# A change to a kernel

A Trainium2 kernel in raw Bass. Each change is traced through the code before it is run; then its result is given, and at the end why.

## The reference

~~~python
import numpy as np
import jax
import jax.numpy as jnp
def _softmax(x, axis=-1):
    return jax.nn.softmax(x, axis=axis)
def _gelu(x):
    return jax.nn.gelu(x, approximate=True)
def _silu(x):
    return jax.nn.silu(x)
def _sigmoid(x):
    return jax.nn.sigmoid(x)
def _layernorm(x, axis=-1, eps=1e-5):
    m = jnp.mean(x, axis=axis, keepdims=True)
    v = jnp.var(x, axis=axis, keepdims=True)
    return (x - m) / jnp.sqrt(v + eps)
def _scatter_add(tgt, idx, src, axis=0):
    return tgt.at[idx].add(src)
def _segment_sum(src, seg, n):
    return jax.ops.segment_sum(src, seg, n)
kernel_name = 'mk_adj_preln_d1_adj_128_10e8f1'
def setup_inputs(seed: int = 0):
    np.random.seed(seed)
    _w = jnp.asarray
    def _rec_inputs():
        import jax
        import jax.numpy as jnp
        _gk = jax.random.key(seed)
        x = -0.000929 + 1 * jax.random.normal(jax.random.fold_in(_gk, 1), (8192, 128), jnp.float32)
        _a = jax.random.bernoulli(jax.random.fold_in(_gk, 2), 0.000488281, (8192, 8192))
        adj = _a.astype(jnp.int32)
        return x, adj
    x, adj = _rec_inputs()
    def _L0_gnn_setup():
        import jax, jax.numpy as jnp
        import numpy as np
        NEG_INF = -9000000000000000.0
        ALPHA = 0.2
        key = jax.random.key(seed)
        k1, k2, k3, k4 = jax.random.split(key, 4)
        N, F_in, F_out = (8192, 128, 128)
        x = jax.random.normal(k1, (N, F_in), dtype=jnp.float32)
        adj = jax.random.randint(k2, (N, N), 0, 2, dtype=jnp.int32)
        W = jax.random.normal(k3, (F_in, F_out), dtype=jnp.float32) * (1.0 / np.sqrt(F_in))
        a = jax.random.normal(k4, (2 * F_out, 1), dtype=jnp.float32) * (1.0 / np.sqrt(2 * F_out))
        return {'x': x, 'adj': adj, 'W': W, 'a': a}
    _L0_gnn_all = _L0_gnn_setup()
    _L0_gnn_in = {k: v for k, v in _L0_gnn_all.items() if k in ('W', 'a', )}
    del _L0_gnn_all
    return {
        "x": x,
        "adj": adj,
        "L0_gnn_W": _L0_gnn_in["W"],
        "L0_gnn_a": _L0_gnn_in["a"],
    }
def reference(x, adj, L0_gnn_W, L0_gnn_a):
    import jax
    import jax.numpy as jnp
    def _L0_gnn_ref(x, adj, W, a):
        import jax, jax.numpy as jnp
        import numpy as np
        NEG_INF = -9000000000000000.0
        ALPHA = 0.2
        h = x @ W
        F_out = h.shape[1]
        a_src = a[:F_out, 0]
        a_dst = a[F_out:, 0]
        s_src = h @ a_src
        s_dst = h @ a_dst
        e = jax.nn.leaky_relu(s_src[:, None] + s_dst[None, :], negative_slope=ALPHA)
        e = jnp.where(adj > 0, e, jnp.float32(NEG_INF))
        attention = jax.nn.softmax(e, axis=1)
        h_prime = attention @ h
        return h_prime
    h = jnp.maximum(_layernorm(x, axis=-1), 0.0)
    x = x + _L0_gnn_ref(h, adj, L0_gnn_W, L0_gnn_a)
    return x
_drawn_inputs = setup_inputs
def setup_inputs(seed=0):
    import zlib
    import numpy as np
    out = dict(_drawn_inputs(seed))
    spreads = {}
    factors = {}
    for name, (base, spread) in spreads.items():
        noise = np.random.default_rng([zlib.crc32(name.encode()), seed]).standard_normal(out[name].shape)
        drawn = base * np.exp(spread * noise) if base else spread * noise
        out[name] = jnp.asarray(drawn.astype(out[name].dtype))
    for name, factor in factors.items():
        out[name] = (out[name] * factor).astype(out[name].dtype)
    return out
~~~

## The kernel

This version passes the check below. Parts that the changes do not touch are left out, as marked.

~~~python
import concourse.bass as bass
from concourse import mybir
from contextlib import ExitStack
P = 128
N = 8192
F = 128
TILES = N // P
QUARTER = TILES // 4
STAT_GROUPS = [(0, 8), (8, 16), (16, 32), (32, 48), (48, 64)]
FOUR = 4
FOURS = TILES // FOUR
BATCH = 2
BATCHES = TILES // BATCH
EARLY_MASKS = (3, 4)
VECTOR_MASKS = {3: (2, 3), 4: (4, 5)}
FIRST_DONE = len(EARLY_MASKS) + sum(len(units) for units in VECTOR_MASKS.values())
BUFS = 4
LOGITS_LAG = 2
SUM_LAG = 3
COUNT_LAG = 1
RECORD_LAG = 2
SUMS_LAG = 4
GROUP_ENDS = (9, 19, 31)
GROUPS = len(GROUP_ENDS)
GROUP_STARTS = (0, 10, 20)
LAST = BATCHES - 1
BY_TILE = (30, 31)
SCALED = (29, 30)
SCALED_BANK = 1
WORD_BANKS = ((6, 7), (0, 4))
BIT_COLS = 512
BITS = N // BIT_COLS
PARTS = 4
UNITS = BATCH * PARTS
PART = N // PARTS
PART_BITS = BITS // PARTS
STORE_RUNS = ((0, 5), (5, 10), (10, 14), (14, 15))
SLOTS = 8
OWN = 6
SHARED = SLOTS - OWN
COLUMNS = 2 * OWN + SHARED
WIDE = 16
ROW = F + 2
S_COL, D_COL = F, F + 1
MORE = WIDE - SLOTS
REC = MORE + 4
REC_S, REC_NODE, REC_ONE = MORE, MORE + 1, MORE + 2
SUMS = F + 2
EPS = 1e-5
ALPHA = 0.2
MASKED = 9e15
EXP_BIAS = 127 * BIT_COLS
MEAN_KEY = EXP_BIAS - 1
MAGIC = 0x5F3759DF
NEWTON_STEPS = 3
SKIP = 100000.0
class Count:
    def __init__(self, sem, credit=0):
        self.sem, self.base, self.n, self.total = sem, credit, 0, credit
    def add(self, ins):
        ins.then_inc(self.sem, 1)
        self.n += 1
        return self.value()
    def value(self):
        return self.base + self.n
    def enter(self, i, per):
        self.total += self.n
        self.base, self.n, self.per = i * per + self.total, 0, per
    def leave(self, times):
        assert self.n == self.per, f"{self.n} signals in the loop's body, not {self.per}"
        self.total += times * self.per
        self.base, self.n = self.total, 0
def gat_kernel(nc, x, adj, W, a, out):
    f32, bf16 = mybir.dt.float32, mybir.dt.bfloat16
    i32, u32 = mybir.dt.int32, mybir.dt.uint32
    ALU, ACT, AX = mybir.AluOpType, mybir.ActivationFunctionType, mybir.AxisListType
    table = nc.dram_tensor("table", (1 + N, ROW), f32).ap()
    mean_place, node_rows = table[0:1, :], table[1:1 + N, :]
    ctx = ExitStack()
    with ctx:
        def sb(name, shape, dt):
            return ctx.enter_context(nc.sbuf_tensor(name, shape, dt))
        def sem(name):
            return ctx.enter_context(nc.semaphore(name))
        adj_buf = sb("adj_buf", [P, UNITS, PART], i32)
        mask_buf = sb("mask_buf", [P, UNITS, PART], bf16)
        gathered = sb("gathered", [P, BUFS, BATCH * SLOTS * ROW], f32)
        g_cols = [gathered[:, buf, :].rearrange("p (k n) -> p k n", n=ROW) for buf in range(BUFS)]
# ... lines 89 to 92 left out
        normed, relu_t = [work[:, 0], work[:, 1]], [work[:, 2], work[:, 3]]
        scaled = work[:, :, :, :].rearrange("p a b f -> p (a b) f")
        e_blk, p_t = normed[0], relu_t[0]
        h_blk = x_all[:, 0:FOUR, :]
        x_row, o_row, d_diag = normed[1][:, 0, :], normed[1][:, 1, :], normed[1][:, 2, :]
        dense_adj = adj_buf[:, 0:UNITS // 2, :].rearrange("p u n -> p (u n)")
        dense_d = adj_buf[:, UNITS // 2:, :].rearrange("p u n -> p (u n)").bitcast(f32)
        dense_e = mask_buf[:, :, :].rearrange("p u n -> p (u n)").bitcast(f32)
# ... lines 101 to 105 left out
        ident = sb("ident", [P, P], f32)
        ones = sb("ones", [P, P], f32)
        ones_b = sb("ones_b", [P, P], bf16)
        before = sb("before", [P, P], bf16)
# ... lines 110 to 137 left out
        both = sb("both", [P, SHARED], f32)
# ... lines 139 to 156 left out
        weight = sb("weight", [P, BATCH, SLOTS], f32)
        weight_s = sb("weight_s", [P, len(SCALED), BATCH, SLOTS], f32)
        r4 = sb("r4", [P, BATCH], f32)
        w_rec = sb("w_rec", [P, REC], f32)
# ... lines 161 to 177 left out
        banks = ctx.enter_context(nc.psum_tensor("banks", [P, 8, 512], f32))
        sums_banks = (5, 1, 5)
        dve_step = sem("dve_step")
        x_loaded = [sem(f"x_loaded{k}") for k in range(len(STAT_GROUPS))]
        w_loaded, iotas, const_made = sem("w_loaded"), sem("iotas"), sem("const_made")
        w_transposed, w_copied, wa_made, w_ready = sem("w_transposed"), sem("w_copied"), sem("wa_made"), sem("w_ready")
        rstd_ready, normed_act, normed_pool, transposed = (
            sem("rstd_ready"), sem("normed_act"), sem("normed_pool"), sem("transposed"))
        relu_ready, projected, rows_ready, sd_ready = sem("relu_ready"), sem("projected"), sem("rows_ready"), sem("sd_ready")
        rows_stored = [sem(f"rows_stored{k}") for k in range(4)]
        r_summed, mean_ready, mean_taken, mean_stored = (
            sem("r_summed"), sem("mean_ready"), sem("mean_taken"), sem("mean_stored"))
        adj_loaded = [sem(f"adj_loaded{k}") for k in range(UNITS // 2)]
        mask_ready, part_packed, words_read = sem("mask_ready"), sem("part_packed"), sem("words_read")
        index_ready = sem("index_ready")
        gathers_done = [sem(f"gathers_done{k}") for k in range(BUFS)]
        end_gathers_done = [sem(f"end_gathers_done{b}") for b in range(BATCH)]
        out_stored = [sem(f"out_stored{g}") for g in range(GROUPS)]
        logits_ready, exp_ready, out_ready = sem("logits_ready"), sem("exp_ready"), sem("out_ready")
        wide_flagged, prefix_ready, one_hot_ready, records_added = (
            sem("wide_flagged"), sem("prefix_ready"), sem("one_hot_ready"), sem("records_added"))
        sums_added, sums_closed = sem("sums_added"), sem("sums_closed")
        records_closed, records_read = sem("records_closed"), sem("records_read")
        w_index_ready, w_gathers, w_logits, w_exp, w_out_ready, w_stored = (
            sem("w_index_ready"), sem("w_gathers"), sem("w_logits"), sem("w_exp"), sem("w_out_ready"), sem("w_stored"))
        weights_ready, row_scaled, row_added = sem("weights_ready"), sem("row_scaled"), sem("row_added")
        unfit_ready, unfit_summed, verdict = sem("unfit_ready"), sem("unfit_summed"), sem("verdict")
        dn_diag, dn_bcast, dn_adj, dn_x, dn_h, dn_out = (
            sem("dn_diag"), sem("dn_bcast"), sem("dn_adj"), sem("dn_x"), sem("dn_h"), sem("dn_out"))
        dn_row, dn_step, dn_sum = sem("dn_row"), sem("dn_step"), sem("dn_sum")
        keys_made, a_loaded = sem("keys_made"), sem("a_loaded")
        dn_max, dn_exp, dn_blk, dn_tr, dn_pt, dn_mm, dn_o = (
            sem("dn_max"), sem("dn_exp"), sem("dn_blk"), sem("dn_tr"), sem("dn_pt"), sem("dn_mm"), sem("dn_o"))
        def rows_of(dram, t, tiles):
            q, c = t // FOUR, t % FOUR
            return dram[q * FOUR * P:(q + 1) * FOUR * P, :].rearrange("(p c) n -> p c n", c=FOUR)[:, c:c + tiles, :]
        def tile_of(buffer, t):
            return buffer[:, bass.ds(t, 1), :].rearrange("p a f -> p (a f)")
        def group_of(i):
            return sum(1 for end in GROUP_ENDS if i > end)
        stores_in = [16 * (sum(1 for lo, _ in STORE_RUNS if group_of(lo * FOUR // BATCH) == g)
                           + (1 + BATCH if end == LAST else 0)) for g, end in enumerate(GROUP_ENDS)]
        def indexed(i, parts=BATCH):
            return i + sum(1 for j in BY_TILE if j < i) + (parts - 1 if i in BY_TILE else 0) + 1
        block = ctx.enter_context(nc.Block())
        @block.sync
        def _(sp):
            for k, (lo, hi) in enumerate(STAT_GROUPS):
                sp.dma_start(x_all[:, lo:hi, :].rearrange("p (q c) f -> p q (c f)", c=FOUR), x[lo * P:hi * P, :].rearrange("(q p c) f -> p q (c f)", p=P, c=FOUR)
                             ).then_inc(x_loaded[k], 16)
            def load_two(i, u):
                source = rows_of(adj, i * BATCH + u // PARTS, 1)[:, 0, u % PARTS * PART:(u % PARTS + 2) * PART]
                sp.dma_start(adj_buf[:, u:u + 2, :].rearrange("p u n -> p (u n)"), source).then_inc(adj_loaded[u // 2], 16)
            def load_batch(i):
                for u in range(0, UNITS, 2):
                    sp.wait_ge(mask_ready, (i - 1) * UNITS + u + 2)
                    load_two(i, u)
            def store_fours(lo, hi, group):
                sp.wait_ge(out_ready, hi * FOUR // BATCH)
                sp.dma_start(out[lo * FOUR * P:hi * FOUR * P, :].rearrange("(q p c) f -> p q (c f)", p=P, c=FOUR),
                             x_all[:, lo * FOUR:hi * FOUR, :].rearrange("p (q c) f -> p q (c f)", c=FOUR)
                             ).then_inc(out_stored[group], 16)
            def store_tiles(t, tiles, ready, group):
                sp.wait_ge(out_ready, ready)
                sp.dma_start(rows_of(out, t, tiles), x_all[:, t:t + tiles, :]).then_inc(out_stored[group], 16)
            for u in range(0, UNITS, 2):
                load_two(0, u)
            for i in range(1, BATCHES):
                load_batch(i)
            for lo, hi in STORE_RUNS:
                store_fours(lo, hi, group_of(lo * FOUR // BATCH))
            store_tiles((LAST - 1) * BATCH, BATCH, LAST, group_of(LAST))
            for b in range(BATCH):
                store_tiles(LAST * BATCH + b, 1, BATCHES + b, group_of(LAST))
            for g in range(GROUPS):
                sp.wait_ge(out_stored[g], stores_in[g])
            sp.wait_ge(w_stored, 16 * GROUPS)
            sp.wait_ge(verdict, 1)
            unfit_nodes = sp.value_load(unfit_n[0:1, 0:1], min_val=0, max_val=N)
            with sp.If(unfit_nodes > 0):
                sp.nop().then_inc(dn_out, 16)
                with sp.Fori(0, TILES) as t:
                    sp.wait_ge(dn_o, t + 1)
                    sp.dma_start(dense_adj, adj[bass.ts(t, P), :]).then_inc(dn_adj, 16)
                    sp.dma_start(x_row, x[bass.ts(t, P), :]).then_inc(dn_x, 16)
                    sp.dma_start(sd_row, node_rows[bass.ts(t, P), S_COL:ROW]).then_inc(dn_x, 16)
                    with sp.Fori(0, TILES // 4) as j:
                        sp.wait_ge(dn_mm, t * (TILES // 4) + j + 1)
                        sp.dma_start(h_blk, node_rows[bass.ts(j, 4 * P), 0:F].rearrange("(b p) f -> p b f", p=P)).then_inc(dn_h, 16)
                    sp.wait_ge(dn_o, t + 2)
                    sp.dma_start(out[bass.ts(t, P), :], o_row).then_inc(dn_out, 16)
                sp.wait_ge(dn_out, 16 * (TILES + 1))
        @block.gpsimd
        def _(pool):
# ... lines 272 to 277 left out
            def normalize(g, par):
                pool.wait_ge(rstd_ready, g + 1)
                if not among_first_two(g):
                    pool.wait_ge(transposed, g - 1)
                for b in (2, 3):
                    t = g * FOUR + b
                    ins = nc.gpsimd.tensor_scalar(normed[par][:, b], x_all[:, t, :], mv_all[:, t, 0:1], rstd[:, t:t + 1],
                                                  ALU.subtract, ALU.mult)
                ins.then_inc(normed_pool, 1)
# ... lines 287 to 296 left out
            def gather(buf, lo, hi, done_sem):
                for k in range(lo, hi):
                    nc.gpsimd.indirect_dma_start(
                        g_cols[buf][:, k, :], None, table, bass.IndirectOffsetOnAxis(index[:, buf, k:k + 1], 0),
                        bounds_check=N, oob_is_err=False).then_inc(done_sem, 16)
            def gather_batch(i):
                buf = i % BUFS
                if i >= BUFS:
                    pool.wait_ge(out_ready, i - BUFS + 1)
                if i == LAST:
                    pool.wait_ge(index_ready, indexed(i, 1))
# ... lines 308 to 311 left out
                elif i in BY_TILE:
# ... lines 313 to 315 left out
                    gather(buf, OWN, COLUMNS, gathers_done[buf])
                else:
                    pool.wait_ge(index_ready, indexed(i))
                    gather(buf, 0, COLUMNS, gathers_done[buf])
            def wide_gather(g):
                pool.wait_ge(w_index_ready, g + 1)
                for k in range(MORE):
                    nc.gpsimd.indirect_dma_start(
                        w_gathered[:, k, :], None, table, bass.IndirectOffsetOnAxis(w_index[:, g, k:k + 1], 0),
                        bounds_check=N, oob_is_err=False).then_inc(w_gathers, 16)
                nc.gpsimd.indirect_dma_start(
                    w_x[:, g, :], None, x, bass.IndirectOffsetOnAxis(w_index[:, g, MORE:MORE + 1], 0),
                    bounds_check=N - 1, oob_is_err=False).then_inc(w_gathers, 16)
            def wide_store(g):
                pool.wait_ge(out_stored[g], stores_in[g])
                pool.wait_ge(w_out_ready, g + 1)
                nc.gpsimd.indirect_dma_start(
                    out, bass.IndirectOffsetOnAxis(w_index[:, g, MORE:MORE + 1], 0), w_x[:, g, :], None,
                    bounds_check=N - 1, oob_is_err=False).then_inc(w_stored, 16)
            for i in range(BATCHES):
                gather_batch(i)
                for g in range(GROUPS - 1):
# ... lines 338 to 343 left out
        def _(act):
# ... lines 345 to 351 left out
            def normalize(g, par):
                act.wait_ge(rstd_ready, g + 1)
                if not among_first_two(g):
                    act.wait_ge(transposed, g - 1)
                for b in (0, 1):
                    t = g * FOUR + b
                    ins = nc.scalar.activation(normed[par][:, b], tile_of(x_all, t), ACT.Identity,
                                               bias=nbias[:, bass.ds(t, 1)], scale=rstd[:, bass.ds(t, 1)])
                ins.then_inc(normed_act, 1)
            def relu_rows(g, par):
                act.wait_ge(transposed, g + 1)
                if not among_first_two(g):
                    act.wait_ge(projected, g - 1)
                nc.scalar.activation(relu_t[par].rearrange("p b f -> p (b f)"), banks[:, par, :], ACT.Relu,
                                     accum_out=r_sums[:, bass.ds(g, 1)]).then_inc(relu_ready, 1)
            def take_rows(g, par):
                act.wait_ge(projected, g + 1)
                nc.scalar.copy(rows_all[:, bass.ds(g * FOUR, FOUR), :].rearrange("p (u w) n -> p u (w n)", u=2),
                               banks[:, 2 + 2 * par:4 + 2 * par, 0:2 * ROW]).then_inc(rows_ready, 1)
            def project(g, par, first=False, last=False):
                if not last:
                    normalize(g + 1, 1 - par)
                relu_rows(g, par)
                if not first:
                    take_rows(g - 1, 1 - par)
            def store_rows(k):
                act.wait_ge(rows_ready, (k + 1) * (FOURS // 4))
                act.dma_start(node_rows[k * QUARTER * P:(k + 1) * QUARTER * P, :].rearrange("(q p c) n -> p q (c n)", p=P, c=FOUR),
                              rows_all[:, k * QUARTER:(k + 1) * QUARTER, :].rearrange("p (q c) n -> p q (c n)", c=FOUR)
                              ).then_inc(rows_stored[k], 16)
            def mask(i, u):
                act.wait_ge(adj_loaded[u // 2], 16 * (i + 1))
                if i > 0:
                    act.wait_ge(part_packed, (i - 1) * UNITS + u + 1)
                nc.scalar.activation(mask_buf[:, u], adj_buf[:, u], ACT.Sign, bias=minus_half[:]).then_inc(mask_ready, 1)
            normalize(0, 0)
            for g in range(FOURS):
                project(g, g % 2, first=(g == 0), last=(g == FOURS - 1))
                if g in EARLY_MASKS:
                    mask(0, EARLY_MASKS.index(g))
                if g in (5, 9, 13):
                    store_rows(g // 4 - 1)
            take_rows(FOURS - 1, 1)
            store_rows(3)
            def softmax(i):
                act.wait_ge(logits_ready, i + 1)
                nc.scalar.activation(prob[:, i % 2], e2[:, i % 2], ACT.Exp).then_inc(exp_ready, 1)
            def softmax_tile(i, b):
                act.wait_ge(logits_ready, i + 1 + b)
                nc.scalar.activation(prob[:, i % 2, b], e2[:, i % 2, b], ACT.Exp).then_inc(exp_ready, 1)
            def wide_softmax(g):
                act.wait_ge(w_logits, g + 1)
                nc.scalar.activation(w_prob[:], w_score[:], ACT.Exp, bias=w_m[:, 0:1]).then_inc(w_exp, 1)
            act.wait_ge(mask_ready, FIRST_DONE)
            for i in range(BATCHES):
                for u in range(FIRST_DONE if i == 0 else 0, UNITS):
                    mask(i, u)
                    if u == 2 and i >= SUM_LAG:
                        softmax(i - SUM_LAG)
                    for g in range(GROUPS - 1):
                        if u == 5 and i == GROUP_ENDS[g] + 7:
                            wide_softmax(g)
                    if u == 6 and i == LAST:
                        softmax(LAST - 2)
            def scale(j):
                act.wait_ge(weights_ready, j + 1)
                for b in range(BATCH):
                    for k in range(SLOTS):
                        n = b * SLOTS + k
                        if j > 0:
                            act.wait_ge(row_added, (j - 1) * BATCH * SLOTS + n + 1)
                        nc.scalar.activation(scaled[:, n], g_view[SCALED[j] % BUFS][b][:, k, 0:F], ACT.Identity,
                                             bias=zeros[:, 0:1], scale=weight_s[:, j, b, k:k + 1]).then_inc(row_scaled, 1)
            scale(0)
            softmax(LAST - 1)
            scale(1)
            for b in range(BATCH):
                softmax_tile(LAST, b)
            wide_softmax(GROUPS - 1)
            act.wait_ge(verdict, 1)
            unfit_nodes = act.value_load(unfit_n[0:1, 0:1], min_val=0, max_val=N)
            with act.If(unfit_nodes > 0):
                act.nop().then_inc(dn_pt, 1)
                with act.Fori(0, TILES) as t:
                    act.wait_ge(dn_max, t + 1)
                    nc.scalar.activation(dense_e, dense_e, ACT.Exp, bias=cols[:, 0:1], accum_out=cols[:, 1:2]
                                         ).then_inc(dn_exp, 1)
                    act.wait_ge(dn_exp, t + 1)
                    with act.Fori(0, TILES // 4) as j:
                        act.wait_ge(dn_tr, t * (TILES // 4) + j + 1)
                        nc.scalar.copy(e_blk, dense_e[:, bass.ds(j * (4 * P), 4 * P)].rearrange("p (b f) -> p b f", b=4)
                                       ).then_inc(dn_blk, 1)
                        act.wait_ge(dn_tr, t * (TILES // 4) + j + 2)
                        act.wait_ge(dn_mm, t * (TILES // 4) + j + 1)
                        nc.scalar.copy(p_t, banks[:, 4, :].rearrange("p (b f) -> p b f", b=4)).then_inc(dn_pt, 1)
        @block.vector
        def _(dve):
            done = Count(dve_step)
            def settled():
                dve.wait_ge(dve_step, done.value())
# ... lines 452 to 461 left out
            dve.wait_ge(iotas, 6)
            v.tensor_scalar(ident[:], diff, 0.0, None, ALU.is_equal)
            v.tensor_scalar(before[:], diff, 0.0, None, ALU.is_gt)
            done.add(v.tensor_copy(column_1[:], column))
# ... lines 466 to 496 left out
            def masks(units):
                for u in units:
                    dve.wait_ge(adj_loaded[u // 2], 16)
                    done.add(v.tensor_scalar(mask_buf[:, u], adj_buf[:, u], 0.0, 2.0, ALU.is_gt, ALU.mult))
                dve.wait_ge(mask_ready, units[0])
                for u in units:
                    settled()
                    v.tensor_scalar(mask_buf[:, u], mask_buf[:, u], 1.0, None, ALU.subtract).then_inc(mask_ready, 1)
# ... lines 505 to 530 left out
            def find_words(i, b):
                bank = banks[:, WORD_BANKS[i % 2][b]]
                dve.wait_ge(part_packed, i * UNITS + PARTS * (b + 1))
                done.add(v.max(words[:, b, 0:8], bank))
                settled()
                v.match_replace(rest[:, b], words[:, b, 0:8], bank, -float(1 << BITS)).then_inc(words_read, 1)
                dve.wait_ge(words_read, i * BATCH + b + 1)
                done.add(v.max(words[:, b, 8:16], rest[:, b]))
                settled()
            def decode(i, lo=0, hi=BATCH, beside=()):
                B, par = slice(lo, hi), i % BUFS
                beside = iter(beside)
# ... lines 543 to 618 left out
                settled()
                for _ in beside:
                    done.add(v.memset(fence[:], 0.0))
                    settled()
            def make_records(i):
                ring = i % BUFS
                if i >= BUFS:
                    dve.wait_ge(records_added, i - BUFS + 1)
                last_two = slice(WIDE - SHARED, WIDE)
                v.tensor_tensor(ninth[:, 1:2], top[:, 1, SLOTS:SLOTS + 1], moved[:, 0:1], ALU.max)
                v.tensor_copy(ninth[:, 0:1], top[:, 0, SLOTS:SLOTS + 1])
                v.tensor_copy(rec[:, ring, 0, 0:MORE], top[:, 0, SLOTS:])
                v.tensor_copy(rec[:, ring, 1, 0:MORE - SHARED], top[:, 1, SLOTS:WIDE - SHARED])
                v.tensor_tensor(rec[:, ring, 1, MORE - SHARED:MORE], top[:, 1, last_two], moved[:], ALU.max)
                v.scalar_tensor_tensor(unfit[:, 4], top[:, 1, last_two], float(EXP_BIAS), both[:], ALU.is_ge, ALU.mult)
                v.tensor_copy(rec[:, ring, :, REC_S], sd_all[:, i * BATCH:(i + 1) * BATCH, 0])
                done.add(v.tensor_scalar(rec[:, ring, :, REC_NODE], node0[:], float(i // 2 * FOUR * P + i % 2 * BATCH), None, ALU.add))
                settled()
                v.tensor_scalar(is_wide[:, ring], ninth[:], float(EXP_BIAS), None, ALU.is_ge).then_inc(wide_flagged, 1)
                done.add(v.tensor_tensor(unfit_all[:], unfit_all[:], unfit[:], ALU.max))
            def place_wide(i):
                par = i % BUFS
                dve.wait_ge(wide_flagged, i + 1)
                dve.wait_ge(prefix_ready, i + 1)
                v.scalar_tensor_tensor(pos[:], banks[:, 2, 0:BATCH], wide_base[:, 0:1], is_wide[:, par], ALU.add, ALU.mult)
                yield
                v.tensor_tensor(wide_base[:], wide_base[:], banks[:, 2, BATCH:BATCH + 1], ALU.add)
                v.tensor_scalar(unfit[:, 3], pos[:], float(P), None, ALU.subtract)
                if i >= BUFS:
                    dve.wait_ge(sums_added, i - BUFS + 1)
                for b in range(BATCH):
                    ins = v.tensor_scalar(one_hot[:, par, b], column_1[:], pos[:, b:b + 1], None, ALU.is_equal)
                ins.then_inc(one_hot_ready, 1)
                yield
                if i in GROUP_ENDS:
                    v.memset(wide_base[:], 1.0)
                    yield
            def logits(i, lo=0, hi=BATCH):
                par, B, two = i % BUFS, slice(lo, hi), i % 2
                if i == LAST:
                    dve.wait_ge(end_gathers_done[0], 16 * SLOTS)
                    if hi == BATCH:
                        dve.wait_ge(end_gathers_done[1], 16 * OWN)
                else:
                    dve.wait_ge(gathers_done[par], 16 * COLUMNS * (i // BUFS + 1))
                for b in range(lo, hi):
                    v.tensor_scalar(e[:, b], g_view[par][b][:, :, D_COL], sd_all[:, i * BATCH + b, 0:1], None, ALU.add)
                yield
                v.scalar_tensor_tensor(e2[:, two, B], e[:, B], ALPHA, e[:, B], ALU.mult, ALU.max)
                yield
                v.tensor_tensor(e[:, B], e2[:, two, B], masked[:, par, B], ALU.add)
                yield
                v.tensor_reduce(max_sum[:, par, B, 0], e[:, B], AX.X, ALU.max)
                yield
                v.tensor_tensor(e2[:, two, B], e[:, B], max_sum[:, par, B, 0:1].to_broadcast([P, hi - lo, SLOTS]), ALU.subtract
                                ).then_inc(logits_ready, 1)
                yield
            def scaled_weights(j):
                i, two = SCALED[j], SCALED[j] % 2
                sums = max_sum[:, i % BUFS, :, 1]
                dve.wait_ge(exp_ready, i + 1)
                v.tensor_reduce(sums, prob[:, two], AX.X, ALU.add)
                yield
                v.reciprocal(r4[:], sums)
                yield
                v.tensor_tensor(weight_s[:, j], prob[:, two], r4[:].unsqueeze(2).to_broadcast([P, BATCH, SLOTS]), ALU.mult
                                ).then_inc(weights_ready, 1)
                yield
            def take_added(j):
                at = j * BATCH * F
                rows = x_all[:, SCALED[j] * BATCH:(SCALED[j] + 1) * BATCH, :].rearrange("p b f -> p (b f)")
                dve.wait_ge(row_added, (j + 1) * BATCH * SLOTS)
                v.tensor_tensor(rows, rows, banks[:, SCALED_BANK, at:at + BATCH * F], ALU.add).then_inc(out_ready, 1)
            def chained(one, other):
                yield from one
                yield from other
            def alone(steps):
                for _ in steps:
                    done.add(v.memset(fence[:], 0.0))
                    settled()
            def weighted_sum(i, lo=0, hi=BATCH, beside=()):
                par, B, two = i % BUFS, slice(lo, hi), i % 2
                beside = iter(beside)
                dve.wait_ge(exp_ready, i + 1 + (lo if i == LAST else 0))
                l4 = max_sum[:, par, B, 1]
                next(beside, None)
                done.add(v.tensor_reduce(l4, prob[:, two, B], AX.X, ALU.add))
                settled()
                next(beside, None)
                done.add(v.reciprocal(r4[:, B], l4))
                settled()
                next(beside, None)
                done.add(v.tensor_tensor(weight[:, B], prob[:, two, B], r4[:, B].unsqueeze(2).to_broadcast([P, hi - lo, SLOTS]), ALU.mult))
                at = [x_all[:, i * BATCH + b, :] for b in range(BATCH)]
                for k in range(SLOTS):
                    settled()
                    next(beside, None)
                    for b in range(lo, hi):
                        ins = v.scalar_tensor_tensor(at[b], g_view[par][b][:, k, 0:F], weight[:, b, k:k + 1], at[b],
                                                     ALU.mult, ALU.add)
                    if k < SLOTS - 1:
                        done.add(ins)
                ins.then_inc(out_ready, 1)
            def wide_index(g):
                dve.wait_ge(records_closed, g + 1)
# ... lines 724 to 779 left out
            def wide_steps(i):
                for g in range(GROUPS - 1):
                    if i == GROUP_ENDS[g] + 2:
                        wide_index(g)
                    if i == GROUP_ENDS[g] + 6:
                        wide_logits(g)
                    if i == GROUP_ENDS[g] + 7:
                        wide_sum(g)
            for i in range(LAST):
                find_words(i, 0)
                if i in BY_TILE:
                    decode(i, 0, 1)
                if i >= SUM_LAG:
                    weighted_sum(i - SUM_LAG, beside=logits(i - LOGITS_LAG))
                elif i >= LOGITS_LAG:
                    alone(logits(i - LOGITS_LAG))
                find_words(i, 1)
                decode(i, 1 if i in BY_TILE else 0, BATCH, beside=place_wide(i - COUNT_LAG) if i >= COUNT_LAG else ())
                make_records(i)
                wide_steps(i)
            find_words(LAST, 0)
            decode(LAST, 0, 1)
            weighted_sum(LAST - 3, beside=chained(logits(LAST - 2), scaled_weights(0)))
            find_words(LAST, 1)
            decode(LAST, 1, BATCH, beside=place_wide(LAST - 1))
            make_records(LAST)
            alone(logits(LAST - 1))
            alone(place_wide(LAST))
            alone(scaled_weights(1))
            done.add(v.tensor_tensor(unfit_all[:], unfit_all[:], unfit[:], ALU.max))
            settled()
            done.add(v.tensor_reduce(unfit_top[:], unfit_all[:], AX.XY, ALU.max))
            settled()
            v.tensor_scalar(unfit_top[:], unfit_top[:], 0.0, None, ALU.is_gt).then_inc(unfit_ready, 1)
            wide_index(GROUPS - 1)
            dve.wait_ge(unfit_summed, 1)
            v.tensor_copy(unfit_n[:], banks[:, 2, 8:9]).then_inc(verdict, 1)
            take_added(0)
            alone(logits(LAST, 0, 1))
            take_added(1)
            weighted_sum(LAST, 0, 1)
            alone(logits(LAST, 1, BATCH))
            weighted_sum(LAST, 1, BATCH)
            wide_logits(GROUPS - 1)
            wide_sum(GROUPS - 1)
            dve.wait_ge(verdict, 1)
            unfit_nodes = dve.value_load(unfit_n[0:1, 0:1], min_val=0, max_val=N)
            with dve.If(unfit_nodes > 0):
                dve.nop().then_inc(dn_row, 1)
                dve.nop().then_inc(dn_o, 1)
                dve.nop().then_inc(dn_step, 1)
                with dve.Fori(0, FOURS) as q:
                    for c in range(FOUR):
                        dve.wait_ge(dn_bcast, q * FOUR + (c + 1))
                        v.tensor_scalar(d_diag, ident[:], sd_all[:, q * FOUR + c, 1:2], None, ALU.mult).then_inc(dn_diag, 1)
                        dve.wait_ge(dn_bcast, q * FOUR + (c + 2))
                        v.tensor_copy(dense_d[:, bass.ds(q * (FOUR * P), FOUR * P)].rearrange("p (n c) -> p n c", c=FOUR)[:, :, c],
                                      banks[:, 4, 0:P]).then_inc(dn_row, 1)
# ... lines 838 to 842 left out
                    def dense_settled():
                        dve.wait_ge(dn_step, dense.value())
# ... lines 845 to 867 left out
        def _(pe):
            mm = nc.tensor.matmul
            pe.wait_ge(const_made, 1)
            pe.wait_ge(w_loaded, 16)
            nc.tensor.transpose(banks[:, 6, 0:P], w_ext[:, 0:F], ident[:]).then_inc(w_transposed, 1)
            pe.wait_ge(w_copied, 1)
            pe.wait_ge(a_loaded, 32)
            mm(banks[:, 7, 0:2], w_t, a_sb[:], start=True, stop=True).then_inc(wa_made, 1)
            pe.wait_ge(w_ready, 1)
            def transpose_rows(g, par):
                pe.wait_ge(normed_act, g + 1)
                pe.wait_ge(normed_pool, g + 1)
                if not among_first_two(g):
                    pe.wait_ge(relu_ready, g - 1)
                for b in range(FOUR):
                    ins = nc.tensor.transpose(banks[:, par, b * P:(b + 1) * P], normed[par][:, b], ident[:])
                ins.then_inc(transposed, 1)
            def project(g, par):
                pe.wait_ge(relu_ready, g + 1)
                if not among_first_two(g):
                    pe.wait_ge(rows_ready, g - 1)
                for b in range(FOUR):
                    at = b % 2 * ROW
                    ins = mm(banks[:, 2 + 2 * par + b // 2, at:at + ROW], relu_t[par][:, b], w_ext[:], start=True, stop=True)
                ins.then_inc(projected, 1)
            def project_pair(q, last=False):
                transpose_rows(2 * q + 1, 1)
                project(2 * q, 0)
                if not last:
                    transpose_rows(2 * q + 2, 0)
                project(2 * q + 1, 1)
# ... lines 899 to 901 left out
            pe.wait_ge(r_summed, 1)
            mm(banks[:, 0, 0:F], r_sum_cols[:], w_ext[:, 0:F], start=True, stop=True).then_inc(mean_ready, 1)
            pe.wait_ge(rows_ready, FOURS)
            pe.wait_ge(keys_made, 1)
            def pack(i, u):
                b, h = u // PARTS, u % PARTS
                bank = banks[:, WORD_BANKS[i % 2][b]]
                pe.wait_ge(mask_ready, i * UNITS + u + 1)
                if h == 0:
                    if i >= 2:
                        pe.wait_ge(words_read, (i - 2) * BATCH + b + 1)
                    if i == 1:
                        pe.wait_ge(mean_taken, 1)
                    mm(bank, ones_b[0:3, :], key_rows[0:3, :], start=True, stop=False)
                for c in range(PART_BITS):
                    ins = mm(bank, bit_ident[:, h * PART_BITS + c], mask_buf[:, u, c * BIT_COLS:(c + 1) * BIT_COLS],
                             start=False, stop=(h == PARTS - 1 and c == PART_BITS - 1))
                ins.then_inc(part_packed, 1)
            def count_wide(i):
                wide = is_wide[:, i % BUFS]
                pe.wait_ge(wide_flagged, i + 1)
                if i > 0:
                    pe.wait_ge(one_hot_ready, i)
                for b in range(BATCH):
                    mm(banks[:, 2, b:b + 1], before[:], wide[:, b:b + 1], start=True, stop=(b == 0))
                    for c in range(b):
                        mm(banks[:, 2, b:b + 1], ones_b[:], wide[:, c:c + 1], start=False, stop=(c == b - 1))
                for b in range(BATCH):
                    ins = mm(banks[:, 2, BATCH:BATCH + 1], ones_b[:], wide[:, b:b + 1], start=(b == 0), stop=(b == BATCH - 1))
                ins.then_inc(prefix_ready, 1)
            def add_records(i):
                if i in GROUP_STARTS:
                    if i > 0:
                        pe.wait_ge(records_read, group_of(i))
                    add_zeros(records, start=True, stop=False)
                pe.wait_ge(one_hot_ready, i + 1)
                for b in range(BATCH):
                    ins = mm(banks[:, 3, 0:REC], one_hot[:, i % BUFS, b], rec[:, i % BUFS, b], start=False, stop=False)
                ins.then_inc(records_added, 1)
                if i in GROUP_ENDS:
                    add_zeros(records, start=False, stop=True).then_inc(records_closed, 1)
            def add_sums(i):
                group = group_of(i)
                if i in GROUP_STARTS:
                    if sums_banks[group] in sums_banks[:group]:
                        pe.wait_ge(w_out_ready, sums_banks.index(sums_banks[group]) + 1)
                    add_zeros(sums[group], start=True, stop=False)
                pe.wait_ge(out_ready, i + 1 + (BATCH - 1 if i == LAST else 0))
                bank = sums_banks[group]
                for b in range(BATCH):
                    mm(banks[:, bank, 0:F], one_hot[:, i % BUFS, b], x_all[:, i * BATCH + b, :], start=False, stop=False)
                    ins = mm(banks[:, bank, F:SUMS], one_hot[:, i % BUFS, b], max_sum[:, i % BUFS, b], start=False, stop=False)
                ins.then_inc(sums_added, 1)
                if i in GROUP_ENDS:
                    add_zeros(sums[group], start=False, stop=True).then_inc(sums_closed, 1)
            def add_zeros(region, start, stop):
                return mm(region, ones[:], zeros[:, 0:region.shape[1]], start=start, stop=stop)
            records = banks[:, 3, 0:REC]
            sums = [banks[:, bank, 0:SUMS] for bank in sums_banks]
            for i in range(BATCHES):
                pack(i, 0)
                if i >= SUMS_LAG:
                    add_sums(i - SUMS_LAG)
                for u in (1, 2):
                    pack(i, u)
                if i >= RECORD_LAG:
                    add_records(i - RECORD_LAG)
                pack(i, 3)
                if i >= COUNT_LAG:
                    count_wide(i - COUNT_LAG)
                for u in range(4, UNITS):
                    pack(i, u)
            def add_rows(j, lo, hi):
                for n in range(lo, hi):
                    k = n % SLOTS
                    at = (j * BATCH + n // SLOTS) * F
                    pe.wait_ge(row_scaled, j * BATCH * SLOTS + n + 1)
                    mm(banks[:, SCALED_BANK, at:at + F], ident[:], scaled[:, n], start=(k == 0), stop=(k == SLOTS - 1)
                       ).then_inc(row_added, 1)
            add_sums(LAST - 3)
            add_rows(0, 0, SLOTS)
            add_records(LAST - 1)
            add_rows(0, SLOTS, BATCH * SLOTS)
            count_wide(LAST)
            add_records(LAST)
            pe.wait_ge(unfit_ready, 1)
            mm(banks[:, 2, 8:9], ones[:], unfit_top[:], start=True, stop=True).then_inc(unfit_summed, 1)
            add_sums(LAST - 2)
            add_rows(1, 0, BATCH * SLOTS)
            for i in (LAST - 1, LAST):
                add_sums(i)
            pe.wait_ge(verdict, 1)
            unfit_nodes = pe.value_load(unfit_n[0:1, 0:1], min_val=0, max_val=N)
            with pe.If(unfit_nodes > 0):
                pe.nop().then_inc(dn_bcast, 1)
                pe.nop().then_inc(dn_tr, 1)
                pe.nop().then_inc(dn_mm, 1)
                with pe.Fori(0, TILES) as j:
                    pe.wait_ge(dn_diag, j + 1)
                    pe.wait_ge(dn_row, j + 1)
                    mm(banks[:, 4, 0:P], ones[:], d_diag, start=True, stop=True).then_inc(dn_bcast, 1)
                pe.wait_ge(dn_row, TILES + 2)
                with pe.Fori(0, TILES) as t:
                    pe.wait_ge(dn_o, t + 1)
                    mm(banks[:, 5, 0:F], ones[:], d_diag, start=True, stop=False)
                    with pe.Fori(0, TILES // 4) as j:
                        at = t * (TILES // 4) + j
                        pe.wait_ge(dn_blk, at + 1)
                        pe.wait_ge(dn_pt, at + 1)
                        for b in range(4):
                            ins = nc.tensor.transpose(banks[:, 4, b * P:(b + 1) * P], e_blk[:, b], ident[:])
                        ins.then_inc(dn_tr, 1)
                        pe.wait_ge(dn_pt, at + 2)
                        pe.wait_ge(dn_h, 16 * at + 16)
                        for b in range(4):
                            ins = mm(banks[:, 5, 0:F], p_t[:, b], h_blk[:, b], start=False, stop=False)
                        ins.then_inc(dn_mm, 1)
                    mm(banks[:, 5, 0:F], ones[:], d_diag, start=False, stop=True).then_inc(dn_sum, 1)
def among_first_two(g):
    return isinstance(g, int) and g < 2
def kernel(**inputs):
    import numpy as np
    import concourse.bacc as bacc
    from concourse.bass_utils import run_bass_kernel_spmd
    nc = bacc.Bacc("TRN2", target_bir_lowering=False, num_devices=1)
    arrays, args = {}, []
    for name in ("x", "adj", "L0_gnn_W", "L0_gnn_a"):
        arrays[f"in_{name}"] = np.ascontiguousarray(inputs[name])
        args.append(nc.dram_tensor(f"in_{name}", arrays[f"in_{name}"].shape,
                                   mybir.dt.from_np(arrays[f"in_{name}"].dtype), kind="ExternalInput").ap())
    args.append(nc.dram_tensor("out", (N, F), mybir.dt.float32, kind="ExternalOutput").ap())
# ... lines 1033 to 1035 left out
~~~

## The check

Each version is built for the chip and then run in the instruction-level simulator with its race detector on. The run must end, and the outputs must be finite and agree with the reference within bounds. A version can fail by a data race, a semaphore race, a deadlock, NaN or inf, wrong values, a read of memory that it has not written, or a refusal by the build. The simulator fills memory that was never written with NaN and refuses most reads of bytes that still belong to an earlier tile.

## Change 1, to the kernel above

~~~diff
--- before.py
+++ after.py
@@ -25,8 +25,8 @@
 GROUP_STARTS = (0, 10, 20)
 LAST = BATCHES - 1
 BY_TILE = (30, 31)
-SCALED = (29, 30)
-SCALED_BANK = 1
+SCALED = (28, 29, 30)
+SCALED_AT = ((6, 0), (1, 0), (1, 2 * 128))
 WORD_BANKS = ((6, 7), (0, 4))
 BIT_COLS = 512
 BITS = N // BIT_COLS
@@ -201,6 +201,7 @@
         w_index_ready, w_gathers, w_logits, w_exp, w_out_ready, w_stored = (
             sem("w_index_ready"), sem("w_gathers"), sem("w_logits"), sem("w_exp"), sem("w_out_ready"), sem("w_stored"))
         weights_ready, row_scaled, row_added = sem("weights_ready"), sem("row_scaled"), sem("row_added")
+        last_loaded = sem("last_loaded")
         unfit_ready, unfit_summed, verdict = sem("unfit_ready"), sem("unfit_summed"), sem("verdict")
         dn_diag, dn_bcast, dn_adj, dn_x, dn_h, dn_out = (
             sem("dn_diag"), sem("dn_bcast"), sem("dn_adj"), sem("dn_x"), sem("dn_h"), sem("dn_out"))
@@ -231,7 +232,12 @@
             def load_batch(i):
                 for u in range(0, UNITS, 2):
                     sp.wait_ge(mask_ready, (i - 1) * UNITS + u + 2)
-                    load_two(i, u)
+                    if i == LAST and u == UNITS - 2:
+                        source = rows_of(adj, i * BATCH + u // PARTS, 1)[:, 0, :]
+                        sp.dma_start(adj_buf[:, u, :], source[:, N - 2 * PART:N - PART]).then_inc(adj_loaded[u // 2], 16)
+                        sp.dma_start(adj_buf[:, u + 1, :], source[:, N - PART:N]).then_inc(last_loaded, 16)
+                    else:
+                        load_two(i, u)
             def store_fours(lo, hi, group):
                 sp.wait_ge(out_ready, hi * FOUR // BATCH)
                 sp.dma_start(out[lo * FOUR * P:hi * FOUR * P, :].rearrange("(q p c) f -> p q (c f)", p=P, c=FOUR),
@@ -380,7 +386,10 @@
                               rows_all[:, k * QUARTER:(k + 1) * QUARTER, :].rearrange("p (q c) n -> p q (c n)", c=FOUR)
                               ).then_inc(rows_stored[k], 16)
             def mask(i, u):
-                act.wait_ge(adj_loaded[u // 2], 16 * (i + 1))
+                if i == LAST and u == UNITS - 1:
+                    act.wait_ge(last_loaded, 16)
+                else:
+                    act.wait_ge(adj_loaded[u // 2], 16 * (i + 1))
                 if i > 0:
                     act.wait_ge(part_packed, (i - 1) * UNITS + u + 1)
                 nc.scalar.activation(mask_buf[:, u], adj_buf[:, u], ACT.Sign, bias=minus_half[:]).then_inc(mask_ready, 1)
@@ -423,8 +432,9 @@
                         nc.scalar.activation(scaled[:, n], g_view[SCALED[j] % BUFS][b][:, k, 0:F], ACT.Identity,
                                              bias=zeros[:, 0:1], scale=weight_s[:, j, b, k:k + 1]).then_inc(row_scaled, 1)
             scale(0)
+            scale(1)
             softmax(LAST - 1)
-            scale(1)
+            scale(2)
             for b in range(BATCH):
                 softmax_tile(LAST, b)
             wide_softmax(GROUPS - 1)
@@ -685,13 +695,10 @@
                                 ).then_inc(weights_ready, 1)
                 yield
             def take_added(j):
-                at = j * BATCH * F
+                bank, left = SCALED_AT[j]
                 rows = x_all[:, SCALED[j] * BATCH:(SCALED[j] + 1) * BATCH, :].rearrange("p b f -> p (b f)")
                 dve.wait_ge(row_added, (j + 1) * BATCH * SLOTS)
-                v.tensor_tensor(rows, rows, banks[:, SCALED_BANK, at:at + BATCH * F], ALU.add).then_inc(out_ready, 1)
-            def chained(one, other):
-                yield from one
-                yield from other
+                v.tensor_tensor(rows, rows, banks[:, bank, left:left + BATCH * F], ALU.add).then_inc(out_ready, 1)
             def alone(steps):
                 for _ in steps:
                     done.add(v.memset(fence[:], 0.0))
@@ -799,13 +806,16 @@
                 wide_steps(i)
             find_words(LAST, 0)
             decode(LAST, 0, 1)
-            weighted_sum(LAST - 3, beside=chained(logits(LAST - 2), scaled_weights(0)))
+            alone(scaled_weights(0))
+            alone(logits(LAST - 2))
+            alone(scaled_weights(1))
+            alone(place_wide(LAST - 1))
             find_words(LAST, 1)
-            decode(LAST, 1, BATCH, beside=place_wide(LAST - 1))
+            decode(LAST, 1, BATCH)
             make_records(LAST)
             alone(logits(LAST - 1))
             alone(place_wide(LAST))
-            alone(scaled_weights(1))
+            alone(scaled_weights(2))
             done.add(v.tensor_tensor(unfit_all[:], unfit_all[:], unfit[:], ALU.max))
             settled()
             done.add(v.tensor_reduce(unfit_top[:], unfit_all[:], AX.XY, ALU.max))
@@ -815,8 +825,9 @@
             dve.wait_ge(unfit_summed, 1)
             v.tensor_copy(unfit_n[:], banks[:, 2, 8:9]).then_inc(verdict, 1)
             take_added(0)
+            take_added(1)
             alone(logits(LAST, 0, 1))
-            take_added(1)
+            take_added(2)
             weighted_sum(LAST, 0, 1)
             alone(logits(LAST, 1, BATCH))
             weighted_sum(LAST, 1, BATCH)
@@ -972,13 +983,13 @@
                 for u in range(4, UNITS):
                     pack(i, u)
             def add_rows(j, lo, hi):
+                bank, left = SCALED_AT[j]
                 for n in range(lo, hi):
-                    k = n % SLOTS
-                    at = (j * BATCH + n // SLOTS) * F
+                    k, at = n % SLOTS, left + n // SLOTS * F
                     pe.wait_ge(row_scaled, j * BATCH * SLOTS + n + 1)
-                    mm(banks[:, SCALED_BANK, at:at + F], ident[:], scaled[:, n], start=(k == 0), stop=(k == SLOTS - 1)
+                    mm(banks[:, bank, at:at + F], ident[:], scaled[:, n], start=(k == 0), stop=(k == SLOTS - 1)
                        ).then_inc(row_added, 1)
-            add_sums(LAST - 3)
+            pe.wait_ge(words_read, LAST * BATCH)
             add_rows(0, 0, SLOTS)
             add_records(LAST - 1)
             add_rows(0, SLOTS, BATCH * SLOTS)
@@ -986,9 +997,10 @@
             add_records(LAST)
             pe.wait_ge(unfit_ready, 1)
             mm(banks[:, 2, 8:9], ones[:], unfit_top[:], start=True, stop=True).then_inc(unfit_summed, 1)
-            add_sums(LAST - 2)
             add_rows(1, 0, BATCH * SLOTS)
-            for i in (LAST - 1, LAST):
+            add_sums(LAST - 3)
+            add_rows(2, 0, BATCH * SLOTS)
+            for i in range(LAST - 2, BATCHES):
                 add_sums(i)
             pe.wait_ge(verdict, 1)
             unfit_nodes = pe.value_load(unfit_n[0:1, 0:1], min_val=0, max_val=N)
~~~

### Trace

1. Hunks in order.
- Constants: SCALED becomes (28, 29, 30); SCALED_AT gives bank 6 col 0, bank 1 col 0, bank 1 col 256. `weight_s` grows to [P, 3, 2, 8].
- New semaphore `last_loaded`.
- `load_batch`: for i=31, u=6 one DMA becomes two, unit 6 on `adj_loaded[3]`, unit 7 on `last_loaded`.
- `mask(31, 7)` waits on `last_loaded`.
- ScalarE tail: scale(0), scale(1), softmax(30), scale(2).
- `take_added` reads SCALED_AT; `chained` goes.
- VectorE tail: `weighted_sum(28)` is replaced by scaled_weights(0), logits(29), scaled_weights(1), place_wide(30), each `alone`; scaled_weights(2) follows place_wide(31).
- take_added(0), (1), (2).
- `add_rows` uses SCALED_AT; PE waits `words_read` >= 62; `add_sums(28)` moves behind add_rows(1); add_rows(2) is new; add_sums 29..31 follow.

2. Split load. PART = 2048. For u=6, `u // PARTS` = 1 and the old source was columns 2·2048 to 4·2048. The new ones are N−4096:N−2048 and N−2048:N, the same bytes. Both DMAs follow `mask_ready` >= 30·8+8 = 248, which covers masks (30,6) and (30,7), the last readers. `adj_loaded[3]` still gets 32 increments of 16, so mask(31,6) waits for 512, its full count. `last_loaded` gets one DMA and is waited at 16. The loads are covered.

3. Which increments meet the new waits? ScalarE issues softmax(i−3) at u==2, so softmax(28) comes at i=31 and gives `exp_ready` = 29; softmax(29) at u==6 gives 30; softmax(30) gives 31. scaled_weights(0) has i=28 and waits 29; (1) waits 30; (2) waits 31. `logits_ready`: logits(28) ran in trip i=30 (29), logits(29) gives 30, logits(30) gives 31. `out_ready` is 28 after weighted_sum(27); take_added(0..2) give 29, 30, 31; the two tile sums give 32, 33. That matches add_sums(28) waiting 29, (29) 30, (30) 31, (31) 31+1+1 = 33, and `store_fours(14,15)` waiting 30 for tiles 56..59, batches 28 and 29.

4. Does the VectorE tail start without a cycle? find_words(31,0) needs `part_packed` >= 252, packs (31,0..3). scaled_weights(0) needs softmax(28), issued after mask(31,2), available. logits(29) needs gather_batch(29), which waits `out_ready` >= 26. scaled_weights(1) needs softmax(29), issued after mask(31,6), which needs `part_packed` >= 247 and the load. place_wide(30) waits `prefix_ready` >= 31 from count_wide(30), issued in PE trip 31 after pack(31,3), needing `one_hot_ready` >= 30 from trip 30. It then waits `sums_added` >= 27, add_sums(26), PE trip 30. It gives `one_hot_ready` = 31. find_words(31,1) needs 256: pack(31,7) needs mask(31,7), which ScalarE issues after softmax(29), which needs logits(29), already done. This stretch moves.

5. place_wide(31) holds `if i >= BUFS: dve.wait_ge(sums_added, i - BUFS + 1)`, so it waits `sums_added` >= 28, that is add_sums(27). PE trip 31 issues `add_sums(i - SUMS_LAG)` = add_sums(27), waiting `out_ready` >= 28 from weighted_sum(27) in VectorE trip 30. The moved add_sums(28) is not needed here, so its move does not block place_wide(31). place_wide(31) also waits `prefix_ready` >= 32 from count_wide(31).

6. Can PE reach count_wide(31)? It stands behind `words_read` >= 62 (find_words(30,1), long done), add_rows(0,0,8), add_records(30), add_rows(0,8,16). add_rows(0) needs `row_scaled` 1..16 from scale(0), which needs `weights_ready` >= 1 only. add_records(30) needs `one_hot_ready` >= 31 (step 4). count_wide(31) needs `wide_flagged` >= 32 from make_records(31), which waits `records_added` >= 28, done in PE trip 29, and sits before logits(30). count_wide(31) is reached, place_wide(31) ends, `one_hot_ready` = 32 and add_records(31) runs. logits(30) needs gather_batch(30); its printed wait is `out_ready` >= 27.

7. PE next stands at `pe.wait_ge(unfit_ready, 1)`, ahead of `add_rows(1, 0, BATCH * SLOTS)`. VectorE raises `unfit_ready` only after `alone(scaled_weights(2))`, in its own order. scaled_weights(2) has i=30 and begins with `dve.wait_ge(exp_ready, i + 1)`, 31, which only softmax(30) gives.

8. ScalarE now issues `scale(1)` before `softmax(LAST - 1)`. scale(1) has j=1 and waits `row_added` >= (j−1)·16+n+1 = n+1 for n = 0..15, at most 16. Is that add_rows(1)? It is not: values 1..16 come from add_rows(0), which PE finishes before count_wide(31). scale(1) also waits `weights_ready` >= 2, given by scaled_weights(1). So scale(1) ends, softmax(30) follows once logits(30) gives 31, scaled_weights(2) runs, `unfit_ready` rises. The suspected cycle is not closed.

9. Rest of the tail. PE sums unfit, add_rows(1) takes `row_scaled` 17..32, then add_sums(28) waits `out_ready` >= 29: take_added(0) needs `row_added` >= 16 and comes after wide_index(2) and `unfit_summed`. wide_index(2) needs `records_closed` >= 3 from add_records(31), done. scale(2) waits `row_added` 17..32 and `weights_ready` >= 3. add_rows(2) follows add_sums(28). take_added(1) needs 32. logits(31,0,1) waits `end_gathers_done[0]`; gather_batch(31) waits `out_ready` >= 28. take_added(2) needs 48 from add_rows(2), which depends on nothing later. softmax_tile follows scale(2). Every wait is met.

10. Bank 6 is WORD_BANKS[0][0], last read by find_words(30,0), whose match_replace gives `words_read` = 61, after a settled max; PE waits 62. Batch 31 packs into banks 0 and 4. take_added(0) reads bank 6 after `row_added` >= 16 and no matmul writes it later. The second `start=True` at column 128 clears bits only, as the Trainium skill's "PSUM — Partial Sum Buffer" states, and the first group is complete by then.

11. Bank 1 holds j=1 at 0:256 and j=2 at 256:512. That page says two engines on one bank and quadrant collide even at disjoint columns. take_added(1) reads 0:256 after `row_added` >= 32 and gives `out_ready` = 30. What orders add_rows(2), writing 256:512, behind it? PE waits before it: add_sums(28) with `out_ready` >= 29, which is take_added(0), and `row_scaled` >= 33+n. scale(2) waits `weights_ready` >= 3, raised before any take_added, and `row_added` >= 17+n. None carries take_added(1). Earlier, `add_sums(LAST - 2)` stood before the second add_rows with `out_ready` >= 30, then take_added(0), the reader of bank 1; that guard is now one count short. take_added(1) and add_rows(2) are both released by take_added(0), so VectorE reads bank 1 while TensorE writes it, with nothing between them.

12. Remaining places. `sums[1]` in bank 1 is read by wide_sum(1) at VectorE trip 26 (lines left out), before take and before weights_ready 2. `prob[:,0]` is read by scaled_weights(0) before logits(30), which softmax(30) waits on. `max_sum` slot 0 is written by scaled_weights(0) after add_sums(24), awaited in place_wide(28). `r4` is settled by `alone`. Gather buffer 0 is not refilled after batch 28. Moving place_wide(30) out of decode relies on its yields, which `alone` fences; decode is partly left out. `weight_s` grows 64 bytes.

13. Weighing. Loads, counts and progress hold; values are in place. The one fault is the unordered pair on bank 1, `take_added(1)` against `add_rows(2, 0, BATCH * SLOTS)`, missing an edge on every schedule and likely overlapping in time. The forecast is a PSUM bank conflict.

Verdict before the run: it fails with a data race (chance of passing: 17 in 100).

### Result

The version failed with a data race.

~~~text
PsumBankConflict: PSUM bank conflict (core 0): DVE READ(banks) and the earlier PE WRITE(banks) both use PSUM bank 1, partitions 0-31, and nothing orders them: the earlier instruction is PE instruction #1609 and engine DVE is only synchronized with PE instructions through #1599.
Prior Instruction I-9891 :  PE Matmult wait:S[row_scaled]>=38 out=[dt.float32@banks_set+768:[[4096, 128], [1, 128]]] in=[dt.float32@work_set+640:[[2048, 128], [1, 128]], dt.float32@ident_set:[[128, 128], [1, 128]]] start_tensor_calc=False stop_tensor_calc=False tile_size=(128, 128) tile_position=(0, 0)  update:S[row_added]++1
Current Instruction I-7422 : DVE TensorTensor wait:S[row_added]>=32 out=[dt.float32@x_all_set+7424:[[8192, 128], [1, 256]]] in=[dt.float32@x_all_set+7424:[[8192, 128], [1, 256]], dt.float32@banks_set+512:[[4096, 128], [1, 256]]] op=AluOpType.add  update:S[out_ready]++1
~~~

## Trying a fix

Step 11 found it: the matmul waiting `row_scaled` >= 38 writes `banks_set+768` in `add_rows(2, ...)`, while the `row_added` >= 32 read at `banks_set+512` is `take_added(1)`. `add_sums(LAST - 2)` must again stand before bank 1's next writer, supplying the `out_ready` >= 30 wait.

~~~diff
--- before.py
+++ after.py
@@ -1000,6 +1000,7 @@
             add_rows(1, 0, BATCH * SLOTS)
             add_sums(LAST - 3)
+            add_sums(LAST - 2)
             add_rows(2, 0, BATCH * SLOTS)
-            for i in range(LAST - 2, BATCHES):
+            for i in (LAST - 1, LAST):
                 add_sums(i)
             pe.wait_ge(verdict, 1)
~~~

`add_sums(LAST - 2)` waits for `out_ready` >= 30, which `take_added(1)` gives on finishing its read, so every write of `add_rows(2, ...)` comes behind it. No cycle closes: `take_added(1)` needs only 32 `row_added`, all issued earlier by PE, and `scale(2)` needs no sums. Batches are still summed in order. The remaining risk is a second fault in the rearranged VectorE tail, partly behind left-out lines of `decode`, that the first message hid. Chance of passing: 86 in 100.

The patched version passed the check.

The run confirms that `out_ready` >= 30 ahead of `add_rows(2, ...)` cures the fault in the simulator; the patched version was not run on a chip. It gives up any overlap of `add_rows(2, ...)` with `take_added(1)`. "must again stand" is too strong: a bare `pe.wait_ge(out_ready, LAST - 1)` there gives the same order. "needs only 32 `row_added`" omits `take_added(0)`, ahead on VectorE. "`scale(2)` needs no sums" leaves out that `scaled_weights(2)` comes after `place_wide(31)`, which waits for `add_sums(27)`; PE issues that one earlier, so still no cycle closes.

## Why change 1 failed

The rule comes from the Trainium skill's "PSUM — Partial Sum Buffer": two engines may not use one bank and quadrant unordered, even at disjoint columns. In the original kernel the wait of `add_sums(LAST - 2)` covered bank 1's only `take_added` read before the second `add_rows`. A chip would be harmed when the two overlap: the page gives error 1004 and mostly wrong reads (not run).

The trace in hindsight. Step 11 decided it: it named the pair on bank 1 and found the guard that the change lost. Steps 4, 5, 7 and 8 hold as well.

Steps 6, 9 and 12 rested partly on left-out lines of `gather_batch`, `wide_index`, `wide_sum` and `decode`. The patched version differs from the failing one only in that `add_sums(LAST - 2)` comes before `add_rows(2, ...)`; its pass settles those doubts for the simulator. The trace named no second fault, and none showed.

To carry over. When a change adds a stage to a tail whose matmul results share a PSUM bank at different columns, list each access to that bank by another engine and recount which increment now meets the wait in front of the next matmul into it.
